# A change to a kernel

A Trainium2 kernel in raw Bass. Each change is traced through the code before it is run; then its result is given, and at the end why.

## The inputs

The reference program's inputs, by name, type and shape:

~~~text
L0_attn_x: float32 [1, 4096, 256]
L0_attn_ln_w: float32 [256]
L0_attn_ln_b: float32 [256]
L0_attn_W_in: float32 [256, 768]
L0_attn_conv_w: float32 [384, 3]
L0_attn_A: float32 [16, 16]
L0_attn_Bm: float32 [16, 384]
L0_attn_Cm: float32 [384, 16]
L0_attn_W_out: float32 [384, 256]
L0_ffn_sim_matrix: float32 [256, 16]
L0_ffn_gates: float32 [16]
L0_ffn_q_proj: float32 [16, 256, 128]
L0_ffn_k_proj: float32 [16, 256, 128]
L0_ffn_v_proj: float32 [16, 256, 128]
L0_ffn_o_proj: float32 [16, 128, 256]
L0_c: float32 [1, 256]
L0_wmod: float32 [256, 1536]
~~~

## The kernel

This version passes the check below. Parts that the changes do not touch are left out, as marked.

~~~python
from contextlib import ExitStack
import concourse.bass as bass
from concourse import mybir
F32 = mybir.dt.float32
F32R = mybir.dt.float32r
ALU = mybir.AluOpType
ACT = mybir.ActivationFunctionType
AX_X = mybir.AxisListType.X
def adaln_block_kernel(nc, x, ln_w, ln_b, w_in, conv_w, a_mat, a_mat_t, bm_t, cm_t, w_out,
                       sim, gates, q_proj, k_proj, v_proj, o_proj, cond, wmod, out):
    P = 128
    N, C = x.shape
    KC = C // P
    INNER = w_in.shape[1] // 2
    FI = INNER // P
    S = a_mat.shape[0]
    TAPS = conv_w.shape[1]
    E, _, H = q_proj.shape
    BT = 512
    TT = BT // P
    NB = N // BT
    NT = N // P
# ... lines 23 to 39 left out
    def wait(eng, sem, value):
        if not isinstance(value, int) or value > 0:
            eng.wait_ge(sem, value)
    class Link:
# ... lines 44 to 48 left out
        def done(self, ins):
            ins.then_inc(self.sem, 1)
            self.n += 1
        def wait(self):
            self.eng.wait_ge(self.sem, self.base + self.n)
# ... lines 54 to 66 left out
    with ExitStack() as whole:
# ... lines 68 to 71 left out
        def sem(name):
            return whole.enter_context(nc.semaphore(name))
        sb = alloc(whole)
        ident = sb("ident", [P, P])
        ones_f = sb("ones_f", [P, P])
        ones_r = sb("ones_r", [1, P], F32R)
        modv = sb("modv", [P, 6, C])
# ... lines 79 to 81 left out
        ps = whole.enter_context(nc.psum_tensor("ps", [P, 8, 512], F32))
# ... lines 83 to 101 left out
        xt = carve([TT, C])
        hb = carve([TT, C])
        sg = carve([FI, BT])
        n2 = carve([TT, C], at=2 * X2_COLS)
        ht = carve([KC, BT], at=3 * X2_COLS)
        h2 = carve([TT, C])
        x2 = carve([TT, C])
        gy = carve([FI, BT])
        h2t = carve([KC, BT])
        wmod_at = taken[0]
        data = carve([FI, BT + TAPS - 1])
        cv = carve([FI, BT])
        wmod_ld = carve([KC, 6 * C], at=wmod_at)
        win = carve([KC, 2 * INNER], at=5 * X2_COLS)
        cm_ld = carve([INNER], at=4 * X2_COLS)[0:3 * S]
        c_bc = carve([KC, P], at=4 * X2_COLS + INNER)
        simt = carve([KC, E], at=4 * X2_COLS + INNER + KC * P)
        powers_t = carve([2, P], at=4 * X2_COLS + INNER + KC * P + KC * E)
        w_third = carve([KC, 3, H], at=6 * X2_COLS + FI * BT)
        assert 2 * N <= taken[0]
        memory_r = sb("memory_r", [P, 4 * INNER * KC + 4 * KC * BT], F32R)
        WIN_COLS, XT_COLS = KC * 2 * INNER, KC * BT
        win_hi = memory_r[:, 0:WIN_COLS].rearrange("p (k n) -> p k n", k=KC)
        win_lo = memory_r[:, WIN_COLS:2 * WIN_COLS].rearrange("p (k n) -> p k n", k=KC)
        xt_parts = memory_r[:, 2 * WIN_COLS:].rearrange("p (q l k n) -> p q l k n", q=2, l=2, k=KC)
        xt_hi = [xt_parts[:, q, 0] for q in range(2)]
        xt_lo = [xt_parts[:, q, 1] for q in range(2)]
# ... lines 129 to 134 left out
        w_hi = sb("w_hi", [P, KC, E, 3, H], F32R)
        w_lo = sb("w_lo", [P, KC, E, 3, H], F32R)
        wst = sb("wst", [P, 2, KC, 3, H])
# ... lines 138 to 142 left out
        sn = sb("sn", [P, KC, E])
        sim_sq = sb("sim_sq", [P, KC, E])
        sig_gates = sb("sig_gates", [P, E])
        col_inv = sb("col_inv", [P, E])
        half_e = sb("half_e", [P, E])
        wout = sb("wout", [P, FI, C])
        cm_parts = sb("cm_parts", [3 * S, INNER], F32R)
        rank = sb("rank", [P, TT, E])
        c_col = sb("c_col", [P, KC])
        c_sig = sb("c_sig", [P, KC])
        lnw = sb("lnw", [P, KC])
        lnb = sb("lnb", [P, KC])
        cw = sb("cw", [P, FI, TAPS])
# ... lines 156 to 182 left out
        w_sum = sb("w_sum", [P, TT, 1])
        g_tmp = w_all[:].rearrange("p n e -> p (n e)").rearrange("p (g c) -> p g c", g=2)
        carriers = sem("carriers")
        params_in = sem("params_in")
        zeroed = sem("zeroed")
# ... lines 188 to 194 stand in the diff
        pool_const = sem("pool_const")
        sig_ready = sem("sig_ready")
        win_hi_ready = sem("win_hi_ready")
        cm_hi_ready = sem("cm_hi_ready")
        pre_dve = sem("pre_dve")
# ... lines 200 to 202 left out
        mod_mm = sem("mod_mm")
        mod_copied = sem("mod_copied")
        mod_ready = sem("mod_ready")
        parts_ready = sem("parts_ready")
        colnorm_mm = sem("colnorm_mm")
        col_ss = sem("col_ss")
        pow_mm = sem("pow_mm")
        pow_ready = sem("pow_ready")
# ... lines 211 to 216 left out
        ht_ready = sem("ht_ready")
        ht_lo_ready = sem("ht_lo_ready")
# ... lines 219 to 268 left out
        max_red = sem("max_red")
        h_scaled = sem("h_scaled")
        win_free = sem("win_free")
        STEPS = TT * E
        MOE_BANKS, QK_BANK = 4, 7
# ... lines 274 to 280 stand in the diff
        def w_arrived(eng, e):
            eng.wait_ge(w_in_sem[W_STAGE[e]], 16 * 3 * (W_STAGE[:e].count(W_STAGE[e]) + 1))
        MAX_FROM, MAX_EARLY = 6, TT * (KG - 1)
        SCAN_AT = {1 + 2 * k: k for k in range(SCAN)}
        PE_TRANSPOSE_N2, PE_Y, PE_OUT, PE_PROJECT, PE_TRANSPOSE_H2, PE_LOGITS, PE_BU = 19, 24, 27, 31, 40, 44, 49
# ... lines 286 to 294 left out
        def pw_m(k, shift=0):
            return powers[:, k, pad - S * shift:pad - S * shift + P]
        with nc.Block() as block:
            @block.sync
            def _(sp):
# ... lines 300 to 311 stand in the diff
                    (bmt[:], bm_t.rearrange("(f p) s -> p f s", p=P)),
                    (wout[:], w_out.rearrange("(f p) n -> p f n", p=P)),
                ] + cm_rows
                assert len(params) == N_PARAMS
# ... lines 316 to 318 left out
                for g in range(NB):
                    rows = slice(S * g, S * g + S)
# ... lines 321 to 391 left out
            def _(pool):
# ... lines 393 to 397 left out
                nc.gpsimd.memset(ones_f[:], 1.0).then_inc(pool_const, 1)
                pool.wait_ge(pool_const, 1)
                nc.gpsimd.affine_select(out=ident[:], in_=ones_f[:], compare_op=ALU.is_equal, fill=0.0, base=0,
# ... lines 401 to 405 left out
                def inv_std(i, p, n):
                    pool.wait_ge(mv_ready, upto(i, p, 2, n + 1))
                    link_a.done(nc.gpsimd.tensor_tensor(var_eps[:, n], mv[:, n, :, 1], eps[:], ALU.add))
# ... lines 409 to 414 left out
                def low_hidden(i, p):
                    pool.wait_ge(ht_ready, upto(i, p, 1, 1))
                    nc.gpsimd.tensor_tensor(xt_lo[1 - p], ht, xt_hi[1 - p].bitcast(F32), ALU.subtract
                                            ).then_inc(ht_lo_ready, 1)
                def second_norm(i, p):
                    link_b.block(i, p)
                    pool.wait_ge(mv2_ready, upto(i, p, 1, 1))
                    link_b.done(nc.gpsimd.tensor_tensor(var_eps[:, 2], mv[:, 2, :, 1], eps[:], ALU.add))
                    link_b.wait()
                    nc.gpsimd.tensor_tensor(rs[:, 2], var_eps[:, 2], minus_half[:], ALU.pow).then_inc(rs2_ready, 1)
                def residual(i, p):
                    pool.wait_ge(n2_ready, upto(i, p, 1, 1))
                    ga = modv[:, 2:3, :].to_broadcast([P, TT, C])
# ... lines 428 to 431 left out
                    nc.gpsimd.tensor_tensor(x2, xt, hb, ALU.add).then_inc(r_ready, 1)
# ... lines 433 to 435 left out
                def row_norms(i, p):
# ... lines 437 to 439 left out
                    link_b.done(nc.gpsimd.tensor_scalar(sumsq[:], sumsq[:], 1e-24, None, ALU.max))
# ... lines 441 to 444 left out
                    nc.gpsimd.tensor_tensor(xt_lo[p], h2t, xt_hi[p].bitcast(F32), ALU.subtract
                                            ).then_inc(xlo_ready, 1)
                first_norms(0, 0)
                pool.wait_ge(col_ss, 1)
                nc.gpsimd.tensor_tensor(col_inv[:], col_inv[:], half_e[:], ALU.pow).then_inc(col_inv_ready, 1)
                pool.wait_ge(win_free, 1)
# ... lines 451 to 468 left out
                    if ahead:
                        pieces(ahead, following(i, p), (i + 1, p))
                slots(pool, slot)
            @block.scalar
# ... lines 473 to 487 stand in the diff
                        nc.scalar.copy(w_hi[:, :, e], w_staged[W_STAGE[e]]).then_inc(w_hi_ready, 1)
                def hidden(i, p):
                    act.wait_ge(n2_transposed, upto(i, p, 1, 1))
                    wait(act, moe_mm, upto(i, p, STEPS, -2 * STEPS))
                    for k in range(KC):
                        nc.scalar.activation(ht[:, k], ps[:, X1 + k, :], ACT.Identity,
                                             bias=lnb[:, k:k + 1], scale=lnw[:, k:k + 1])
                        ins = nc.scalar.activation(xt_hi[1 - p][:, k], ps[:, X1 + k, :], ACT.Identity,
                                                   bias=lnb[:, k:k + 1], scale=lnw[:, k:k + 1])
                    ins.then_inc(ht_ready, 1)
                def data_out(i, p, first=False):
# ... lines 499 to 505 stand in the diff
                        nc.scalar.copy(data[:, :, 0:TAPS - 1], data[:, :, BT:BT + TAPS - 1]).then_inc(halo_ready, 1)
                        act.wait_ge(halo_ready, upto(i, p, 1, 0))
                    evacuate_projection(0, FI, i, p)
                def gates_out(i, p):
                    wait(act, out_mm, upto(i, p, 1, 0))
                    evacuate_projection(FI, 2 * FI, i, p)
                def evacuate_projection(f0, f1, i, p):
                    for f in range(f0, f1):
                        act.wait_ge(proj_mm, upto(i, p, 2 * FI, f + 1))
                        src = ps[:, X0 + (f + 2) % 3, :]
                        if f < FI:
                            nc.scalar.copy(data[:, f, TAPS - 1:], src)
                            nc.scalar.mul(cv[:, f], src, cw[:, f, TAPS - 1:TAPS]).then_inc(proj_evac, 1)
                        else:
                            nc.scalar.activation(gy[:, f - FI], src, ACT.Sigmoid).then_inc(proj_evac, 1)
                def conv_sigmoid(i, p):
                    act.wait_ge(conv_ready, upto(i, p, 1, 1))
                    wait(act, bu_mm, upto(i, p, 1, 0))
                    act.wait_ge(ht_lo_ready, upto(i, p, 1, 1))
                    nc.scalar.activation(sg, cv, ACT.Sigmoid).then_inc(csig_ready, 1)
                def bu_store(i, p):
                    act.wait_ge(bu_mm, upto(i, p, 1, 1))
                    wait(act, bu_out, upto(i, p, 16, 0))
                    nc.scalar.copy(bu[:], ps[0:S, X1, :]).then_inc(bu_ready, 1)
# ... lines 530 to 532 left out
                def row_squares(i, p):
# ... lines 534 to 536 left out
                    for t in range(TT):
                        ins = nc.scalar.activation(h2t[:, t // 2, (t % 2) * C:(t % 2 + 1) * C], h2[:, t], ACT.Square,
                                                   accum_out=sumsq[:, t:t + 1])
                    ins.then_inc(sumsq_ready, 1)
                def x_parts(i, p):
                    act.wait_ge(h2_transposed, upto(i, p, 1, 1))
                    act.wait_ge(sumsq_ready, upto(i, p, 1, 1))
                    src = ps[:, X1:X1 + 2, :]
                    nc.scalar.copy(h2t, src)
# ... lines 546 to 548 left out
                    nc.scalar.copy(xt_hi[p], src).then_inc(h2t_ready, 1)
# ... lines 550 to 552 left out
                def evacuate(i, p, t):
                    act.wait_ge(qk_mm, upto(i, p, TT, t + 1))
                    wait(act, qk_out[t % 2], upto(i, p, 16 * TT // 2, 16 * (t // 2)))
                    nc.scalar.copy(qk_st[:, t % 2], ps[:, QK_BANK, 0:2 * P].rearrange("p (a n) -> p a n", a=2)
                                   ).then_inc(qk_ready, 1)
                    act.wait_ge(qk_ready, upto(i, p, TT, t + 1))
                    cols = bass.ds(i * (2 * BT) + p * BT + t * P, P)
                    act.dma_start(qk_dram[:, :, cols], qk_st[:, t % 2]).then_inc(qk_out[t % 2], 16)
                    act.dma_start(v_dram[cols, :], acc[:, t % 2, 2 * H:]).then_inc(v_out[t % 2], 16)
                def last_tile(t):
                    tile, cols = NT - TT + t, slice(N - BT + t * P, N - BT + (t + 1) * P)
                    act.wait_ge(qk_mm, tile + 1)
                    act.wait_ge(qk_out[t % 2], 16 * (tile // 2))
                    nc.scalar.copy(v_all[:, tile], acc[:, t % 2, 2 * H:])
                    nc.scalar.copy(k_t[:, cols], ps[:, QK_BANK, P:2 * P])
                    ins = nc.scalar.copy(k_hi[:, cols], ps[:, QK_BANK, P:2 * P])
                    if t == TT - 1:
                        ins.then_inc(k_hi_ready, 1)
# ... lines 571 to 578 stand in the diff
                split_w(3, 6)
                bu_store(0, 0)
                def pieces(ahead, c, a, tile):
                    if ahead >= 2:
                        hidden(*a)
# ... lines 584 to 597 left out
                hidden(0, 1)
                split_w(6, 9)
                data_out(0, 1)
                split_w(9, 12)
                conv_sigmoid(0, 1)
                gates_out(0, 1)
                split_w(12, 14)
# ... lines 605 to 608 left out
                split_w(14, E)
                exp(0, 0)
                def slot(i, p, ahead):
                    if ahead:
                        pieces(ahead, following(i, p), (i + 1, p), lambda t: evacuate(i, p, t))
                    else:
                        act.wait_ge(q_in, 16)
                        act.wait_ge(moe_mm, (NB - 1) * STEPS)
                        nc.scalar.copy(q_hi[:, 0], q_st[:, 0]).then_inc(q_hi_ready, 1)
                        for t in range(TT):
                            for g in (2 * t, 2 * t + 1):
                                if g < NB - 1:
                                    act.wait_ge(kv_in[g], 32)
                                    nc.scalar.copy(k_hi[:, g * BT:(g + 1) * BT], k_t[:, g * BT:(g + 1) * BT]
# ... lines 623 to 632 left out
            def _(dve):
                link, more = Link(dve, dve_a, DVE_A), Link(dve, dve_b, DVE_B)
                taps = Link(dve, conv_link, TAPS - 2)
                tt, tr, ts = nc.vector.tensor_tensor, nc.vector.tensor_reduce, nc.vector.tensor_scalar
                def split_w(e0, e1):
                    for e in range(e0, e1):
                        dve.wait_ge(w_hi_ready, e + 1)
                        tt(w_lo[:, :, e], w_staged[W_STAGE[e]], w_hi[:, :, e].bitcast(F32), ALU.subtract
                           ).then_inc(w_lo_ready, 1)
                def stats(src, n, chain):
                    for t in range(TT):
                        ins = nc.vector.bn_stats(bst[:, n, t], src[:, t])
                    chain.done(ins)
# ... lines 646 to 650 left out
                def normalize(dst, src, n):
                    for t in range(TT):
                        ins = ts(dst[:, t], src[:, t], mv[:, n, t, 0:1], rs[:, n, t:t + 1], ALU.subtract, ALU.mult)
                    return ins
                def modulate(dst, src, n, first):
                    for t in range(TT):
                        ins = nc.vector.scalar_tensor_tensor(out=dst[:, t], in0=src[:, t], scalar=mv[:, n, t, 0:1],
                                                             in1=modv[:, first], op0=ALU.subtract, op1=ALU.mult)
                    return ins
                def shift(dst, n, second):
                    for t in range(TT):
                        ins = nc.vector.scalar_tensor_tensor(out=dst[:, t], in0=dst[:, t], scalar=rs[:, n, t:t + 1],
                                                             in1=modv[:, second], op0=ALU.mult, op1=ALU.add)
                    return ins
                def norm_piece(n, i, p):
                    if n == 0:
                        link.block(i, p)
                        dve.wait_ge(x_in, upto(i, p, 16, 16))
                        stats(xt, 0, link).then_inc(mv_ready, 1)
                    elif n == 1:
                        wait(dve, r_ready, upto(i, p, 1, 0))
                        dve.wait_ge(mv_ready, upto(i, p, 2, 1))
                        link.done(modulate(hb, xt, 0, 1))
                    elif n == 2:
                        link.wait()
                        dve.wait_ge(rs_ready, upto(i, p, 2, 1))
                        link.done(shift(hb, 0, 0))
                    elif n == 3:
                        link.wait()
                        stats(hb, 1, link).then_inc(mv_ready, 1)
                    else:
                        wait(dve, bu_mm, upto(i, p, 1, 0))
                        dve.wait_ge(rs_ready, upto(i, p, 2, 2))
                        normalize(n2, hb, 1).then_inc(n2_ready, 1)
                def conv_piece(j, i, p):
                    if j == 0:
                        taps.block(i, p)
                        dve.wait_ge(proj_evac, upto(i, p, 2 * FI, FI))
                    else:
                        taps.wait()
                    for f in range(FI):
                        ins = nc.vector.scalar_tensor_tensor(out=cv[:, f], in0=data[:, f, j:j + BT],
                                                             scalar=cw[:, f, j:j + 1], in1=cv[:, f],
                                                             op0=ALU.mult, op1=ALU.add)
                    if j < TAPS - 2:
                        taps.done(ins)
                    else:
                        ins.then_inc(conv_ready, 1)
# ... lines 699 to 716 left out
                def gate_times_y(i, p):
                    dve.wait_ge(y_mm, upto(i, p, 1, 1))
                    dve.wait_ge(proj_evac, upto(i, p, 2 * FI, 2 * FI))
                    tt(gy, gy, ps[:, X0:X0 + FI, :], ALU.mult).then_inc(gy_ready, 1)
# ... lines 721 to 723 left out
                def x2_piece(n, i, p):
                    if n == 0:
# ... lines 726 to 728 left out
                        tt(x2, x2, out_ps, ALU.add).then_inc(x2_ready, 1)
# ... lines 730 to 751 left out
                def route_piece(n, i, p):
                    link = more
                    if n == 0:
                        dve.wait_ge(logits_mm, upto(i, p, 1, 1))
                        dve.wait_ge(inv_norm_ready, upto(i, p, 1, 1))
                        op(tt(lg[:], ps[:, X0, 0:TT * E].rearrange("p (t e) -> p t e", e=E),
                              wide(inv_norm[:].rearrange("p (t a) -> p t a", a=1)), ALU.mult))
                        link.wait()
                        op(tt(lg[:], lg[:], wide(sig_gates[:].rearrange("p (a e) -> p a e", a=1)), ALU.subtract))
                    elif n == 1:
                        link.wait()
                        ts(gated[:], lg[:], 0.0, None, ALU.max)
                        ts(hard[:], lg[:], 0.0, None, ALU.is_gt)
# ... lines 765 to 767 left out
                    elif n == 2:
                        link.wait()
                        tt(shifted[:], gated[:], wide(g_max[:]), ALU.subtract).then_inc(shifted_ready, 1)
                        ts(inactive[:], g_max[:], 0.0, None, ALU.is_le)
                        op(tt(pick[:], lg[:], wide(top[:]), ALU.is_equal))
                        link.wait()
                        op(tt(pick[:], pick[:], rank[:], ALU.mult))
                    elif n == 3:
# ... lines 776 to 778 left out
                        op(tt(first_hot[:], rank[:], wide(top[:]), ALU.is_equal))
                    elif n == 4:
                        link.wait()
                        op(nc.vector.scalar_tensor_tensor(out=lg_rest[:], in0=first_hot[:], scalar=-1e30,
                                                          in1=lg[:], op0=ALU.mult, op1=ALU.add))
                        link.wait()
                        op(tr(top[:], lg_rest[:], AX_X, ALU.max))
                    elif n == 5:
                        link.wait()
                        op(tt(pick[:], lg_rest[:], wide(top[:]), ALU.is_equal))
                        link.wait()
                        op(tt(pick[:], pick[:], rank[:], ALU.mult))
                    elif n == 6:
# ... lines 792 to 794 left out
                        op(tt(pick[:], rank[:], wide(top[:]), ALU.is_equal))
                    elif n == 7:
                        link.wait()
                        op(tt(pick[:], pick[:], first_hot[:], ALU.add))
                        link.wait()
                        op(tt(pick[:], pick[:], wide(inactive[:]), ALU.mult))
                        link.wait()
                        op(tt(pick[:], pick[:], hard[:], ALU.add))
                    elif n == 8:
                        dve.wait_ge(exp_ready, upto(i, p, 1, 1))
                        link.wait()
                        op(tt(pick[:], pick[:], shifted[:], ALU.mult))
                        link.wait()
                        op(tr(w_sum[:], pick[:], AX_X, ALU.add))
                    elif n == 9:
# ... lines 810 to 812 left out
                        op(tt(w_cur[:, p], pick[:], wide(w_sum[:]), ALU.mult))
# ... lines 814 to 817 left out
                def piece(n, kind, c, a, ahead):
                    if kind == "norm" and ahead >= 2:
                        norm_piece(n, *a)
                    elif kind == "conv" and ahead >= 2:
                        conv_piece(n, *a)
# ... lines 823 to 830 left out
                def max_piece(n):
                    g, t = divmod(n, TT)
                    dve.wait_ge(max_mm, n + 1)
                    tr(mx[:, t, g:g + 1], ps[:, X0 + n % 2, :], AX_X, ALU.max).then_inc(max_red, 1)
                def pow_copy(k):
                    dve.wait_ge(pow_mm, k)
                    nc.vector.tensor_copy(powers[:, k, pad:], ps[:, QK_BANK, 0:P])
                    nc.vector.tensor_copy(powers_t[:, k % 2], ps[:, QK_BANK, P:2 * P]).then_inc(pow_ready, 1)
                pre = Link(dve, pre_dve, 0)
                norm_piece(0, 0, 0)
                dve.wait_ge(sig_ready, 1)
                pre.done(tt(c_sig[:], c_sig[:], c_col[:], ALU.mult))
                pre.wait()
# ... lines 844 to 877 stand in the diff
                pre.wait()
                for n, g in enumerate((2, 5)):
                    nc.vector.scalar_tensor_tensor(out=modv[:, g], in0=modv[:, g], scalar=-1.0,
                                                   in1=modv[:, g], op0=ALU.mult, op1=ALU.max)
                    ins = ts(g_tmp[:, n], g_tmp[:, n], -1.0, None, ALU.add)
                pre.done(ins)
                pre.wait()
                for n, g in enumerate((2, 5)):
# ... lines 886 to 901 stand in the diff
                   ).then_inc(parts_ready, 1)
# ... lines 903 to 909 stand in the diff
                    ins = tt(sn[:, k], simt[:, k], col_inv[:], ALU.mult)
                ins.then_inc(sn_ready, 1)
                for k in range(SCAN):
                    scan_step(k, 0, 0)
                    if k < 3:
                        split_w(3 + k, 4 + k)
                    elif SCAN - 4 <= k < SCAN - 1:
                        split_w(6 + k - (SCAN - 4), 7 + k - (SCAN - 4))
                state_parts(0, 0)
                gate_times_y(0, 0)
                for n in range(TAPS - 1):
                    conv_piece(n, 0, 1)
                split_w(9, 12)
                for n in range(X2_PIECES):
                    x2_piece(n, 0, 0)
                split_w(12, E)
                for n in range(ROUTE_PIECES):
                    route_piece(n, 0, 0)
                def slot(i, p, ahead):
                    c, a = following(i, p), (i + 1, p)
                    dve.wait_ge(w_ready, upto(i, p, 1, 1))
                    for s in range(STEPS):
# ... lines 932 to 934 left out
                        if e == 0:
# ... lines 936 to 940 left out
                            ts(dst, src, w, None, ALU.mult).then_inc(moe_acc, 1)
                        else:
                            dve.wait_ge(moe_acc, upto(i, p, STEPS, s))
                            nc.vector.scalar_tensor_tensor(out=dst, in0=src, scalar=w, in1=dst,
                                                           op0=ALU.mult, op1=ALU.add).then_inc(moe_acc, 1)
# ... lines 946 to 954 left out
                                route_piece(s - DVE_ROUTE, *c)
                        elif s >= MAX_FROM and (s - MAX_FROM) % 2 == 1 and (s - MAX_FROM) // 2 < MAX_EARLY:
                            max_piece((s - MAX_FROM) // 2)
                slots(dve, slot)
# ... lines 959 to 975 stand in the diff
                    nc.tensor.matmul(ps[:, QK_BANK, 0:P], mt, m, start=True, stop=True)
                    nc.tensor.matmul(ps[:, QK_BANK, P:2 * P], m, mt, start=True, stop=True).then_inc(pow_mm, 1)
                def n2_transposes(i, p):
                    pe.wait_ge(n2_ready, upto(i, p, 1, 1))
                    for k in range(KC):
                        for t in range(TT):
                            ins = nc.tensor.transpose(ps[:, X1 + k, t * P:(t + 1) * P],
                                                      n2[:, t, k * P:(k + 1) * P], ident[:])
                    ins.then_inc(n2_transposed, 1)
                def project(f, i, p, early=False):
                    if f == 0:
                        pe.wait_ge(ht_lo_ready, upto(i, p, 1, 1))
# ... lines 988 to 992 left out
                    cols = slice(f * P, (f + 1) * P)
                    for k in range(KC):
                        for n, (a, b) in enumerate(((win_hi, xt_hi), (win_hi, xt_lo), (win_lo, xt_hi))):
                            ins = nc.tensor.matmul(ps[:, X0 + (f + 2) % 3, :], a[:, k, cols], b[1 - p][:, k, :],
                                                   start=(k == 0 and n == 0), stop=(k == KC - 1 and n == 2))
                    ins.then_inc(proj_mm, 1)
                def input_term(i, p, first=False):
# ... lines 1000 to 1003 left out
                    for f in range(FI):
                        ins = nc.tensor.matmul(ps[0:S, X1, :], bmt[:, f, :], sg[:, f, :],
                                               start=(f == 0), stop=(f == FI - 1))
                    ins.then_inc(bu_mm, 1)
                def carry_piece(i, p):
                    pe.wait_ge(w_ready, upto(i, p, 1, 0))
                    pe.wait_ge(s_parts_ready, upto(i, p, 1, 0))
                    nc.tensor.matmul(ps[0:S, X0, P:P + 1], powers[:, 0, pad + P - S:pad + P],
                                     scan_s[SCAN % 2][:, GT - 1:GT], start=True, stop=True).then_inc(carry_mm, 1)
                def scan_piece(k, i, p, first=False):
# ... lines 1014 to 1020 left out
                    src, dst = scan_s[k % 2], ps[:, X0, (k % 2) * GT:(k % 2 + 1) * GT]
# ... lines 1022 to 1027 left out
                def y_piece(i, p, ahead):
                    pe.wait_ge(st_in, upto(i, p, 48, 48))
                    pe.wait_ge(bu_ready, upto(i, p, 1, 1))
                    if ahead >= 2:
                        pe.wait_ge(ht_ready, upto(i, p, 1, 2))
                    for f in range(FI):
                        ins = nc.tensor.matmul(ps[:, X0 + f, :], cm_parts[:, f * P:(f + 1) * P], st_parts[:],
                                               start=True, stop=True)
                    ins.then_inc(y_mm, 1)
                def out_piece(i, p):
                    pe.wait_ge(gy_ready, upto(i, p, 1, 1))
                    for t in range(TT):
                        dst = ps[:, X0 + t // 2, (t % 2) * C:(t % 2 + 1) * C]
# ... lines 1041 to 1044 left out
                def h2_transposes(i, p):
# ... lines 1046 to 1048 left out
                    for k in range(KC):
                        for t in range(TT):
                            ins = nc.tensor.transpose(ps[:, X1 + k, t * P:(t + 1) * P],
                                                      h2[:, t, k * P:(k + 1) * P], ident[:])
                    ins.then_inc(h2_transposed, 1)
                def logits_piece(i, p):
                    pe.wait_ge(h2t_ready, upto(i, p, 1, 1))
                    for t in range(TT):
                        for k in range(KC):
                            ins = nc.tensor.matmul(ps[:, X0, t * E:(t + 1) * E], h2t[:, k, t * P:(t + 1) * P],
                                                   sn[:, k, :], start=(k == 0), stop=(k == KC - 1))
                    ins.then_inc(logits_mm, 1)
                def qk_transposes(i, p, t):
                    pe.wait_ge(moe_acc, upto(i, p, STEPS, (t + 1) * E))
                    wait(pe, qk_ready, upto(i, p, TT, t))
                    nc.tensor.transpose(ps[:, QK_BANK, 0:P], acc[:, t % 2, 0:H], ident[:])
                    nc.tensor.transpose(ps[:, QK_BANK, P:2 * P], acc[:, t % 2, H:2 * H], ident[:]).then_inc(qk_mm, 1)
                def max_piece(n):
                    g, t = divmod(n, TT)
                    if n == 0:
                        pe.wait_ge(q_hi_ready, 1)
                    pe.wait_ge(k_hi_ready, g + 1)
                    if n >= 2:
# ... lines 1072 to 1091 stand in the diff
                pe.wait_ge(pow_ready, SCAN)
                for k in range(SCAN):
                    scan_piece(k, 0, 0, first=True)
                for f in range(FI):
                    project(f, 0, 1, early=True)
                pe.wait_ge(parts_ready, 1)
                pe.wait_ge(wout_ready, 1)
# ... lines 1099 to 1109 left out
                def slot(i, p, ahead):
                    c, a = following(i, p), (i + 1, p)
                    pe.wait_ge(xlo_ready, upto(i, p, 1, 1))
                    for s in range(STEPS):
                        t, e = divmod(s, E)
                        wait(pe, moe_acc, upto(i, p, STEPS, s - MOE_BANKS + 1))
                        rows = slice(t * P, (t + 1) * P)
                        for k in range(KC):
                            for n, (x_part, w_part) in enumerate(((xt_hi, w_hi), (xt_hi, w_lo), (xt_lo, w_hi))):
                                ins = nc.tensor.matmul(
                                    ps[:, s % MOE_BANKS, 0:H3], x_part[p][:, k, rows],
                                    w_part[:, k, e].rearrange("p t h -> p (t h)"),
                                    start=(k == 0 and n == 0), stop=(k == KC - 1 and n == 2))
# ... lines 1123 to 1158 left out
        o_hi = sb("o_hi", [P, E, C], F32R)
        o_lo = sb("o_lo", [P, E, C], F32R)
# ... lines 1161 to 1171 left out
        y = carve([2, C], at=2 * N + 4 * BT)
        yo = carve([2, C], at=2 * N + 4 * BT + 2 * C)
        x2b = sb("x2b", [P, TT, C])
# ... lines 1175 to 1240 left out
        with nc.Block() as block:
# ... lines 1242 to 1260 left out
            def _(pool):
                def finish_tile(i, p, t):
                    pool.wait_ge(y_acc, upto(i, p, TT * E, (t + 1) * E))
                    wait(pool, out_done[t % 2], upto(i, p, 16 * TT // 2, 16 * (t // 2)))
                    nc.gpsimd.tensor_tensor(yo[:, t % 2], y[:, t % 2], modv[:, 5], ALU.mult).then_inc(yo_scaled, 1)
# ... lines 1266 to 1268 left out
                    nc.gpsimd.tensor_tensor(yo[:, t % 2], yo[:, t % 2], x2b[:, t], ALU.add).then_inc(yo_ready, 1)
# ... lines 1270 to 1284 left out
                def finish():
                    done = 0
                    for j in range(NT):
# ... lines 1288 to 1293 left out
                        if j % PAIRS == ACT_PAIRS[0]:
                            wait(pool, tail_joined, t - 1)
                            nc.gpsimd.tensor_tensor(total, halves[0], halves[1], ALU.add).then_inc(tail_summed, 1)
                            done += 1
                        else:
                            for n in range(2):
                                pool.wait_ge(tail_summed, done)
                                nc.gpsimd.tensor_tensor(total, total, halves[n], ALU.add).then_inc(tail_summed, 1)
# ... lines 1302 to 1304 left out
            def _(act):
# ... lines 1306 to 1308 left out
                def split_q(i, p):
                    act.wait_ge(q_in, upto(i, p, 16, 16))
                    nc.scalar.copy(q_hi[:, p], q_st[:, p]).then_inc(q_hi_ready, 1)
                def split_v(g):
                    if g < NB - 1:
                        act.wait_ge(kv_in[g], 32)
                    nc.scalar.copy(v_hi[:, g * TT:(g + 1) * TT], v_all[:, g * TT:(g + 1) * TT]).then_inc(v_hi_ready, 1)
                def max_row(i, p):
                    act.wait_ge(neg_mm, upto(i, p, 1, 1))
                    nc.scalar.copy(neg_row[:, p], ps[0:1, NEG_BANK, :]).then_inc(neg_row_ready, 1)
# ... lines 1319 to 1326 left out
                def body(i, p, first, last):
                    more = not last and not (isinstance(i, int) and i == NB // 2 - 1)
                    for j in range(NT):
# ... lines 1330 to 1335 left out
                        if first and O_FROM <= j < O_FROM + E // 2:
                            pair = slice(2 * (j - O_FROM), 2 * (j - O_FROM) + 2)
                            nc.scalar.copy(o_hi[:, pair], o_stage[:, pair]).then_inc(o_hi_ready, 1)
# ... lines 1339 to 1353 left out
                    nc.scalar.copy(ot_hi[:, p], ps[:, O_BANK + p, :]).then_inc(ot_hi_ready, 1)
# ... lines 1355 to 1374 left out
            def _(dve):
# ... lines 1376 to 1412 left out
                def low_part(i, p, j):
                    dve.wait_ge(p_hi_ready, upto(i, p, NT, j + 1))
                    wait(dve, pv_mm, upto(i, p, NT, last_user(j)))
                    nc.vector.tensor_tensor(p_lo[:, j % PB], pf[:, j % PB], p_hi[:, j % PB].bitcast(F32),
                                            ALU.subtract).then_inc(p_lo_ready, 1)
                def accumulate(i, p, j):
                    t, pair = divmod(j, PAIRS)
                    dve.wait_ge(o_mm, upto(i, p, NT, j + 1))
                    for n in range(2):
# ... lines 1422 to 1426 left out
                        else:
                            dve.wait_ge(y_acc, upto(i, p, TT * E, t * E + e))
                            nc.vector.scalar_tensor_tensor(out=y[:, t % 2], in0=src, scalar=w, in1=y[:, t % 2],
                                                           op0=ALU.mult, op1=ALU.add).then_inc(y_acc, 1)
                def low_output(i, p):
                    dve.wait_ge(ot_hi_ready, upto(i, p, 1, 1))
                    nc.vector.tensor_tensor(ot_lo[:, p], ps[:, O_BANK + p, :], ot_hi[:, p].bitcast(F32),
                                            ALU.subtract).then_inc(ot_lo_ready, 1)
# ... lines 1435 to 1463 left out
                def finish():
# ... lines 1465 to 1468 left out
                    def join(t, chain):
# ... lines 1470 to 1475 left out
                        nc.vector.tensor_tensor(yo[:, t % 2], y[:, t % 2], modv[:, 5], ALU.mult).then_inc(yo_scaled, 1)
# ... lines 1477 to 1479 left out
                        nc.vector.tensor_tensor(yo[:, t % 2], yo[:, t % 2], x2b[:, t], ALU.add).then_inc(yo_ready, 1)
                    for j in range(NT):
# ... lines 1482 to 1485 left out
                        for n in range(2):
# ... lines 1487 to 1495 left out
                            else:
                                dve.wait_ge(tail_acc, chain)
                                nc.vector.scalar_tensor_tensor(out=y[:, t % 2], in0=src, scalar=w, in1=y[:, t % 2],
                                                               op0=ALU.mult, op1=ALU.add).then_inc(tail_acc, 1)
# ... lines 1500 to 1621 left out
~~~

## The check

Each version is built for the chip and then run in the instruction-level simulator with its race detector on. The run must end, and the outputs must be finite and agree with the reference within bounds. A version can fail by a data race, a semaphore race, a deadlock, NaN or inf, wrong values, a read of memory that it has not written, or a refusal by the build. The simulator fills memory that was never written with NaN and refuses most reads of bytes that still belong to an earlier tile.

## Change 1, to the kernel above

~~~diff
--- before.py
+++ after.py
@@ -188,7 +188,8 @@
         a_in = sem("a_in")
         x_in = sem("x_in")
         cond_in = sem("cond_in")
-        wmod_in = sem("wmod_in")
+        wmod_in = [sem(f"wmod_in{n}") for n in range(3)]
+        win_in = sem("win_in")
         w_in_sem = [sem(f"w_in{n}") for n in range(3)]
         w_hi_ready = sem("w_hi_ready")
         w_lo_ready = sem("w_lo_ready")
@@ -274,7 +275,7 @@
         X0, X1, X2 = 4, 5, 6
         DVE_A, DVE_B, POOL_A, POOL_B = 4, 23, 2, 2
         DVE_ROUTE = 46
-        N_PARAMS = 11
+        N_PARAMS = 10
         W_STAGE = [e % 3 if e < E - 4 else e % 2 for e in range(E)]
         def w_user(e):
             return max([n for n in range(e) if W_STAGE[n] == W_STAGE[e]] + [-1])
@@ -300,12 +301,16 @@
                 xv = tok_view(x)
                 sp.dma_start(c_col[:], cond).then_inc(cond_in, 16)
                 sp.dma_start(xt, xv[:, 0:TT, :]).then_inc(x_in, 16)
-                sp.dma_start(wmod_ld, wmod.rearrange("(k p) n -> p k n", p=P)).then_inc(wmod_in, 16)
+                for n in range(3):
+                    cols = slice(n * 2 * C, (n + 1) * 2 * C)
+                    sp.dma_start(wmod_ld[:, :, cols], wmod.rearrange("(k p) n -> p k n", p=P)[:, :, cols]
+                                 ).then_inc(wmod_in[n], 16)
+                    if n == 0:
+                        sp.dma_start(win, w_in.rearrange("(k p) n -> p k n", p=P)).then_inc(win_in, 16)
                 cm_rows = [(cm_ld[n * S:(n + 1) * S, :], cm_t) for n in range(3)]
                 params = [
                     (lnw[:], ln_w),
                     (lnb[:], ln_b),
-                    (win, w_in.rearrange("(k p) n -> p k n", p=P)),
                     (simt, sim.rearrange("(k p) e -> p k e", p=P)),
                     (sig_gates[:], gates.rearrange("(a e) -> a e", a=1).to_broadcast([P, E])),
                     (cw[:], conv_w.rearrange("(f p) j -> p f j", p=P)),
@@ -473,15 +478,16 @@
             def _(act):
                 act.wait_ge(cond_in, 16)
                 nc.scalar.activation(c_sig[:], c_col[:], ACT.Sigmoid).then_inc(sig_ready, 1)
+                act.wait_ge(win_in, 16)
+                nc.scalar.copy(win_hi, win).then_inc(win_hi_ready, 1)
+                act.wait_ge(mod_mm, 2)
+                nc.scalar.copy(modv[:, 3], ps[:, X1, C:2 * C])
+                nc.scalar.copy(modv[:, 2], ps[:, X1, 0:C]).then_inc(mod_copied, 1)
                 act.wait_ge(pool_const, 2)
                 nc.scalar.copy(ones_r[:], ones_f[0:1, :])
                 act.wait_ge(params_in, 16 * N_PARAMS)
                 nc.scalar.activation(sig_gates[:], sig_gates[:], ACT.Sigmoid)
-                nc.scalar.copy(win_hi, win).then_inc(win_hi_ready, 1)
                 nc.scalar.copy(cm_parts[:], cm_ld).then_inc(cm_hi_ready, 1)
-                act.wait_ge(mod_mm, 1)
-                nc.scalar.copy(modv[:, 3], ps[:, X1, C:2 * C])
-                nc.scalar.copy(modv[:, 2], ps[:, X1, 0:C]).then_inc(mod_copied, 1)
                 def split_w(e0, e1):
                     for e in range(e0, e1):
                         w_arrived(act, e)
@@ -499,7 +505,7 @@
                     wait(act, conv_ready, upto(i, p, 1, 0))
                     wait(act, u_ready, upto(i, p, 1, 0))
                     if first:
-                        act.wait_ge(mod_mm, 1)
+                        act.wait_ge(mod_mm, 3)
                         nc.scalar.mul(data[:, :, 0:TAPS - 1], ident[:, 0:FI * (TAPS - 1)].rearrange(
                             "p (f j) -> p f j", f=FI), 0.0)
                     else:
@@ -571,8 +577,8 @@
                     nc.scalar.copy(qk_st[:, t % 2, 0], ps[:, QK_BANK, 0:P]).then_inc(qk_ready, 1)
                     act.wait_ge(qk_ready, tile + 1)
                     act.dma_start(qk_dram[:, 0, cols], qk_st[:, t % 2, 0]).then_inc(qk_out[t % 2], 16)
+                hidden(0, 0)
                 split_w(0, 3)
-                hidden(0, 0)
                 data_out(0, 0, first=True)
                 gates_out(0, 0)
                 conv_sigmoid(0, 0)
@@ -844,34 +850,31 @@
                 for k in range(KC):
                     ins = nc.vector.tensor_copy(c_bc[:, k, :], c_sig[:, k:k + 1].to_broadcast([P, P]))
                 pre.done(ins)
+                dve.wait_ge(mod_mm, 1)
+                ts(modv[:, 1], ps[:, X0, C:2 * C], 1.0, None, ALU.add)
+                pre.done(nc.vector.tensor_copy(modv[:, 0], ps[:, X0, 0:C]))
+                pre.wait()
+                norm_piece(1, 0, 0)
+                norm_piece(2, 0, 0)
+                norm_piece(3, 0, 0)
+                dve.wait_ge(mod_mm, 3)
+                nc.vector.tensor_copy(modv[:, 5], ps[:, X2, C:2 * C])
+                ts(modv[:, 4], ps[:, X2, 0:C], 1.0, None, ALU.add)
+                dve.wait_ge(win_hi_ready, 1)
+                tt(win_lo, win, win_hi.bitcast(F32), ALU.subtract).then_inc(win_free, 1)
+                norm_piece(4, 0, 0)
                 dve.wait_ge(a_in, 16 * 2 * NB)
                 dve.wait_ge(pool_const, 2)
                 for blk in (powers[:, 0, pad:], powers_t[:, 0]):
                     ins = tt(blk, blk, ident[:], ALU.add)
                 ins.then_inc(pow_ready, 1)
+                dve.wait_ge(ht_ready, 1)
+                tt(xt_lo[1], ht, xt_hi[1].bitcast(F32), ALU.subtract).then_inc(ht_lo_ready, 1)
+                pow_copy(1)
                 dve.wait_ge(params_in, 16 * N_PARAMS)
                 pre.done(tt(sim_sq[:], simt, simt, ALU.mult))
-                dve.wait_ge(mod_mm, 1)
-                ts(modv[:, 1], ps[:, X0, C:2 * C], 1.0, None, ALU.add)
-                nc.vector.tensor_copy(modv[:, 0], ps[:, X0, 0:C])
-                nc.vector.tensor_copy(modv[:, 5], ps[:, X2, C:2 * C])
-                pre.done(ts(modv[:, 4], ps[:, X2, 0:C], 1.0, None, ALU.add))
+                dve.wait_ge(mod_copied, 1)
                 pre.wait()
-                norm_piece(1, 0, 0)
-                dve.wait_ge(colnorm_mm, 1)
-                ts(col_inv[:], ps[:, QK_BANK, 0:E], 1e-24, None, ALU.max).then_inc(col_ss, 1)
-                norm_piece(2, 0, 0)
-                pow_copy(1)
-                norm_piece(3, 0, 0)
-                pow_copy(2)
-                dve.wait_ge(win_hi_ready, 1)
-                tt(win_lo, win, win_hi.bitcast(F32), ALU.subtract).then_inc(win_free, 1)
-                norm_piece(4, 0, 0)
-                for k in range(3, 5):
-                    pow_copy(k)
-                dve.wait_ge(ht_ready, 1)
-                tt(xt_lo[1], ht, xt_hi[1].bitcast(F32), ALU.subtract).then_inc(ht_lo_ready, 1)
-                dve.wait_ge(mod_copied, 1)
                 for n, g in enumerate((2, 5)):
                     ins = ts(g_tmp[:, n], modv[:, g], 0.0, 2.0, ALU.is_ge, ALU.mult)
                 pre.done(ins)
@@ -886,16 +889,21 @@
                     ins = nc.vector.scalar_tensor_tensor(out=modv[:, g], in0=modv[:, g], scalar=0.25,
                                                          in1=g_tmp[:, n], op0=ALU.max, op1=ALU.mult)
                 ins.then_inc(mod_ready, 1)
-                split_w(0, 3)
-                for n in range(TAPS - 1):
-                    conv_piece(n, 0, 0)
+                for k in range(2, 5):
+                    pow_copy(k)
+                    split_w(k - 2, k - 1)
                 pow_copy(5)
+                conv_piece(0, 0, 0)
+                pow_copy(6)
+                conv_piece(1, 0, 0)
+                pow_copy(7)
+                dve.wait_ge(colnorm_mm, 1)
+                ts(col_inv[:], ps[:, QK_BANK, 2 * P:2 * P + E], 1e-24, None, ALU.max).then_inc(col_ss, 1)
                 norm_piece(0, 0, 1)
                 dve.wait_ge(csig_ready, 1)
                 tt(sg, sg, cv, ALU.mult).then_inc(u_ready, 1)
                 for n in range(1, 4):
                     norm_piece(n, 0, 1)
-                pow_copy(6)
                 dve.wait_ge(cm_hi_ready, 1)
                 third = slice(2 * S, 3 * S)
                 tt(cm_parts[third, :], cm_ld[third, :], cm_parts[third, :].bitcast(F32), ALU.subtract
@@ -903,7 +911,6 @@
                 dve.wait_ge(mod_ready, 1)
                 tt(wout[:], wout[:], modv[:, 2:3, :].to_broadcast([P, FI, C]), ALU.mult).then_inc(wout_ready, 1)
                 norm_piece(4, 0, 1)
-                pow_copy(7)
                 pow_copy(8)
                 dve.wait_ge(col_inv_ready, 1)
                 for k in range(KC):
@@ -959,17 +966,18 @@
             @block.tensor
             def _(pe):
                 pe.wait_ge(pre_dve, 2)
-                pe.wait_ge(wmod_in, 16)
-                for b in range(3):
+                for n in range(3):
+                    pe.wait_ge(wmod_in[n], 16)
                     for k in range(KC):
-                        ins = nc.tensor.matmul(ps[:, X0 + b, :], c_bc[:, k, :], wmod_ld[:, k, b * BT:(b + 1) * BT],
+                        ins = nc.tensor.matmul(ps[:, X0 + n, :], c_bc[:, k, :], wmod_ld[:, k, n * BT:(n + 1) * BT],
                                                start=(k == 0), stop=(k == KC - 1))
-                ins.then_inc(mod_mm, 1)
-                pe.wait_ge(pre_dve, 3)
-                for k in range(KC):
-                    ins = nc.tensor.matmul(ps[:, QK_BANK, 0:E], ones_f[:], sim_sq[:, k, :],
-                                           start=(k == 0), stop=(k == KC - 1))
-                ins.then_inc(colnorm_mm, 1)
+                    ins.then_inc(mod_mm, 1)
+                def column_norms():
+                    pe.wait_ge(pre_dve, 4)
+                    for k in range(KC):
+                        ins = nc.tensor.matmul(ps[:, QK_BANK, 2 * P:2 * P + E], ones_f[:], sim_sq[:, k, :],
+                                               start=(k == 0), stop=(k == KC - 1))
+                    ins.then_inc(colnorm_mm, 1)
                 def next_power(k):
                     pe.wait_ge(pow_ready, k)
                     m, mt = powers[:, k - 1, pad:], powers_t[:, (k - 1) % 2]
@@ -1072,20 +1080,15 @@
                         pe.wait_ge(max_red, n - 1)
                     nc.tensor.matmul(ps[:, X0 + n % 2, :], q_hi[:, 0, t * P:(t + 1) * P], k_hi[:, g * BT:(g + 1) * BT],
                                      start=True, stop=True).then_inc(max_mm, 1)
-                pe.wait_ge(col_ss, 1)
-                for k in range(1, 3):
-                    next_power(k)
                 pe.wait_ge(mod_copied, 1)
                 n2_transposes(0, 0)
-                for k in range(3, 5):
-                    next_power(k)
+                next_power(1)
                 pe.wait_ge(win_free, 1)
                 for f in range(2 * FI):
                     project(f, 0, 0)
-                next_power(5)
+                    next_power(2 + f)
+                column_norms()
                 input_term(0, 0)
-                next_power(6)
-                next_power(7)
                 pe.wait_ge(bu_ready, 1)
                 n2_transposes(0, 1)
                 next_power(8)
~~~

### Trace

1. Hunks in order.
 - Semaphores: `wmod_in` becomes three, `win_in` is new, and `N_PARAMS` goes from 11 to 10.
 - SP: `wmod_ld` loads in three column slices, with `win` after the first.
 - ACT: `win_hi` and the `modv` 3/2 copies move ahead of the `pool_const` and `params_in` waits; `data_out` waits `mod_mm` 3; `hidden(0, 0)` precedes `split_w(0, 3)`.
 - DVE: the prologue is reordered. `col_inv` now reads `ps[:, QK_BANK, 2 * P:2 * P + E]`, and `pow_copy` calls are interleaved with splits and conv pieces.
 - PE: one `mod_mm` increment per bank; `column_norms()` waits `pre_dve` 4 and runs after the projections; `next_power(2 + f)` follows each `project(f, 0, 0)`.

2. DMA counts. The params left are lnw, lnb, simt, sig_gates, cw, bmt, wout and three cm rows: 10, as the assert wants. Each `wmod_in[n]` has one DMA of 16 and one wait for 16, and so has `win_in`. Two transfers never fill one another's count.

3. Column arithmetic. `wmod` has 6*C columns and the old code used b*512 for three banks, so 2*C = 512 and C = 256, KC = 2. Slice n covers 512n to 512n+512, the same bytes the n-th matmul reads. Closed.

4. `pre` counts. c_sig is 1, c_bc is 2 (PE waits 2), the `modv[:, 0]` copy is 3, `sim_sq` is 4. `column_norms` waits 4, so `sim_sq` is complete. `norm_piece(1)` reads modv 1 and `norm_piece(2)` reads modv 0, both after `pre.wait()` at 3. modv 5 and 4 carry no increment, but `sim_sq` follows them on the same strict-FIFO engine and its wait at 4 precedes the `g_tmp` reads. Those also follow `mod_copied`, which covers modv 2.

5. Banks 4 to 6. n = 0, 1, 2 write X0, X1, X2. ACT waits `mod_mm` 2 before X1; DVE waits 1 before X0 and 3 before X2. `n2_transposes(0, 0)` overwrites X1 and X2. Could DVE still be reading X2? `n2_ready` comes from `norm_piece(4)`, later in DVE order than those reads, and `mod_copied` closes ACT's read of X1. `project(0)` writes X2 after `ht_lo_ready`, which follows `ht_ready`, so ACT has finished with it.

6. Was `ident` ordered before only by ACT's `pool_const` wait ahead of `mod_copied`? That wait now comes later, and DVE's `pool_const` wait comes after `norm_piece(4)`. However, `norm_piece(4)` waits `rs_ready` 2, produced by Pool after `affine_select`. The Trainium skill's GPSIMD page says an instruction completes when all eight cores are done, and each core takes its shares in order, so completion of the later one covers the earlier. `ones_f` reaches PE through `pow_ready`. No fault.

7. Power chain. `pow_ready` is 1 after the ident adds and k+1 after `pow_copy(k)`. `next_power(k)` waits k, so bank 7 is not overwritten before `pow_copy(k-1)` has read it. If FI = 3, which the old three-bank rotation and `2 + f` up to 7 suggest, f = 0 gives power 2, f = 2 gives 4, f = 5 gives 7, and `next_power(8)` stands alone. Total increments are 1 + 8 = 9 = SCAN. DVE copies 1, then 2, 3, 4 with splits 0, 1, 2, then 5, 6, 7, 8. Each appears once.

8. Cycle search. DVE signals `pow_ready` 1 before waiting `ht_ready`; PE transposes before `next_power(1)`; ACT runs `hidden` before the splits. `xt_lo[1]` is produced before `pow_copy(1)`, so `project(0)` can start. `split_w(0, 1)` on DVE needs `w_hi_ready` 1, which ACT gives after `hidden`. `conv_piece(0)` needs three evacuations, whose projections precede `next_power(4)`. `conv_piece(0)` and `conv_piece(1)` replace `range(TAPS - 1)`, which needs TAPS = 3; `L0_attn_conv_w` is [384, 3], so it is. Pool waits `col_ss`, which DVE raises before `norm_piece(0, 0, 1)`, so the next x tile and `rs_ready` 3 can follow. No cycle in the printed lines.

9. Buffers. `data` overlays `wmod_ld`; the first write waits `mod_mm` 3, when all three slices have been read. `win` is overwritten by gy only after projections, which follow `win_free`. Closed.

10. Bank 7 with the moved column norms. After f = 5, PE issues `next_power(7)`, whose second matmul does `.then_inc(pow_mm, 1)`, and directly `column_norms()`: `pe.wait_ge(pre_dve, 4)`, then matmuls into `ps[:, QK_BANK, 2 * P:2 * P + E]`. `pre_dve` reached 4 before power 2 was copied, so this wait holds nothing. On DVE, `pow_copy(7)` waits `pow_mm` 7 and reads `ps[:, QK_BANK, 0:P]` and `P:2 * P`. Does anything order those reads against the column norms? PE would need `pow_ready` 8, and it waits that only in `next_power(8)`. DVE waits `colnorm_mm` only after `pow_copy(7)`. Neither side orders the other.

11. Do the disjoint columns 256 and up make it harmless? Bytes 0 to 1023 against 1024 onward lie in the same 2 KiB bank, over the same 128 partitions. The Trainium skill's PSUM page says that a TensorE write and a VectorE read in one bank and quadrant at once collide even at disjoint columns, and that guarding goes by bank. The old code had `pe.wait_ge(col_ss, 1)` before the first power, and each `pow_copy` behind it; that separation is gone. On a schedule where DVE reaches `pow_copy(7)` early, its reads begin just as the norm matmuls run. If `conv_piece(1)` runs long they may miss each other, but no semaphore says so.

12. The later direction is sound: the `col_inv` read precedes `u_ready` and `n2_ready` 2, which PE meets before `next_power(8)`. `start=True` clears bits, not the data of power 7, so values stay right without a collision.

13. Weighing. Counts, aliases and cycles close. What stays open is bank 7: PE's column-norm writes against DVE's `pow_copy(7)` reads, with no order either way. A race detector that covers bank conflicts would be expected to report it. The remaining doubt is whether disjoint columns are flagged when the two miss each other in time.

Verdict before the run: it fails with a data race (chance of passing: 19 in 100).

### Result

The version failed with a data race.

~~~text
PsumBankConflict: PSUM bank conflict (core 0): DVE READ(ps) and the earlier PE WRITE(ps) both use PSUM bank 7, partitions 0-31, and nothing orders them: the earlier instruction is PE instruction #66 and engine DVE is only synchronized with PE instructions through #64.
Prior Instruction I-5941 :  PE Matmult out=[dt.float32@ps_set+3840:[[4096, 128], [1, 16]]] in=[dt.float32@sim_sq_set+16:[[32, 128], [1, 16]], dt.float32@ones_f_set:[[128, 128], [1, 128]]] start_tensor_calc=False stop_tensor_calc=True tile_size=(128, 128) tile_position=(0, 0)  update:S[colnorm_mm]++1
Current Instruction I-2001 : DVE TensorCopy wait:S[pow_mm]>=7 out=[dt.float32@powers_set+1408:[[1728, 128], [1, 128]]] in=[dt.float32@ps_set+3584:[[4096, 128], [1, 128]]] 
~~~

## Trying a fix

Step 10 found this: PE #66 is the last `column_norms` matmul, the DVE read at `ps_set+3584` is `pow_copy(7)`, and its `pow_mm` 7 reaches only #64. The repair must hold `column_norms` until `pow_ready` is 8, which that copy raises.

~~~diff
--- before.py
+++ after.py
@@ -975,4 +975,5 @@
                 def column_norms():
                     pe.wait_ge(pre_dve, 4)
+                    pe.wait_ge(pow_ready, 8)
                     for k in range(KC):
                         ins = nc.tensor.matmul(ps[:, QK_BANK, 2 * P:2 * P + E], ones_f[:], sim_sq[:, k, :],
~~~

`pow_copy(7)` raises `pow_ready` to 8 after both reads, so PE writes bank 7 only then. The new wait closes no visible cycle: before that copy DVE needs `pow_mm` 7, splits 0 to 2 and three evacuations, all available from work PE issues before `column_norms()`. DVE waits `colnorm_mm` only afterwards. The remaining risk is a race in left-out Pool or SP lines that the first error hid; it looks modest. Chance of passing: 83 in 100.

The patched version passed the check.

The pass confirms that ordering the norm matmuls after `pow_copy(7)` clears the fault; the patched version was not run on a chip. The patch cures it and keeps the change, giving up the overlap of the norms with that copy. The forecast's "PE writes bank 7 only then" is too wide: powers 1 to 7 write bank 7 earlier; the new wait holds the norm writes. Its splits also need ACT's `w_hi_ready`, not PE work alone. Its "must" is too strict: by the printed lines, a DVE wait for `colnorm_mm` ahead of `pow_copy(7)` would order the two as well (not run).

## Why change 1 failed

The deciding rule comes from the Trainium skill's PSUM page: two engines may not use one bank and quadrant at once, even at disjoint columns. By that page an actual overlap on a chip raises an error and can spoil the read (not run). Before the change, PE's `pe.wait_ge(col_ss, 1)` kept the norms and all powers apart.

The trace in hindsight. Steps 10 and 11 decided it. PE counts fit FI = 3 of step 7: 6 + 8 + 2 + 6 * 8 + 2 = 66, with #64 closing power 7. SCAN = 9 fits too: the `powers` row of 1728 is 9 * 192, and 7 * 192 + 64 = 1408. Step 9 checks only `gy` against `win`: with `win` at 5 * 1024 = 5120 it would likely also share columns with `x2`, but the body of `carve` is left out. TAPS = 3 (step 8) follows from the inputs list; the patched version's pass supports it, since with more taps `conv_ready` would lack its increment. The result settles step 13's doubt: disjoint columns are flagged when nothing orders the accesses. Step 12's order, DVE's norm read before power 8, was left as it was, and the patched version passed with it. Step 6 rested partly on left-out Pool lines, and the answer to its opening question is no: the old `next_power(1)`, ahead of the transposes, also waited for `pow_ready` 1, which follows DVE's `pool_const` wait.

To carry over. When a matmul is moved among others that share a PSUM bank, check that waits order it, one way or the other, against every access by another engine to the same bank and quadrant, even if the columns are disjoint.
